# A change to a kernel

A Trainium2 kernel in raw Bass. Each change is traced through the code before it is run; then its result is given, and at the end why.

## The inputs

From the reference program:

~~~python
kernel_name = 'mk_conv_preact_d2_conv_nhwc768_r4_8ce5f4'
~~~

The reference program's inputs, by name, type and shape:

~~~text
x: float32 [1, 16, 16, 192]
L0_conv_w_qkv: float32 [576, 192]
L0_conv_b_qkv: float32 [576]
L0_conv_w_pool_q: float32 [3, 3, 1, 16]
L0_conv_w_pool_k: float32 [3, 3, 1, 16]
L0_conv_w_pool_v: float32 [3, 3, 1, 16]
L0_conv_g_q: float32 [16]
L0_conv_b_q: float32 [16]
L0_conv_g_k: float32 [16]
L0_conv_b_k: float32 [16]
L0_conv_g_v: float32 [16]
L0_conv_b_v: float32 [16]
L0_conv_rel_pos_h: float32 [127, 16]
L0_conv_rel_pos_w: float32 [127, 16]
L0_conv_w_proj: float32 [192, 192]
L0_conv_b_proj: float32 [192]
L1_conv_qkv_w: float32 [192, 576]
L1_conv_qkv_b: float32 [576]
L1_conv_FacTu_w: float32 [192, 16]
L1_conv_q_facts_w: float32 [16, 16]
L1_conv_v_facts_w: float32 [16, 16]
L1_conv_FacTv_w: float32 [16, 192]
L1_conv_rel_pos_h: float32 [95, 16]
L1_conv_rel_pos_w: float32 [95, 16]
L1_conv_proj_w: float32 [192, 192]
L1_conv_proj_b: float32 [192]
~~~

## The kernel

This version passes the check below. Parts that the changes do not touch are left out, as marked.

~~~python
from contextlib import ExitStack
import concourse.bass as bass
from concourse import mybir
F32 = mybir.dt.float32
F32R = mybir.dt.float32r
ALU = mybir.AluOpType
ACT = mybir.ActivationFunctionType
AXX = mybir.AxisListType.X
SIDE = 16
TOK = SIDE * SIDE
DIM = 192
HEADS = 12
HD = DIM // HEADS
HALF = DIM // 2
GROUP = 6
QT = TOK // 128
HG = HEADS // 4
PAIRS = HEADS // 2
PARITY = (slice(0, 64), slice(64, 128))
REL = 2 * SIDE - 1
PADDED = SIDE + 2
TAPS = 9
EPS = 1e-5
D_SPLIT = 5
A, B, D, C, E = range(5)
PARTS = {
# ... lines 27 to 32 left out
ROWS = {A: 128, B: 128, D: 128, C: 128, E: 64}
ID0, CEN0, AVG0, SUM0 = 0, 128, 256, 384
STACK0, STACKC0 = SUM0 + 128, SUM0 + 192
NCST = STACKC0 + 64
ROUNDS = (TAPS + 1) // 2
# ... lines 38 to 40 left out
MASK = 63
GRP0 = 65
YB0 = GRP0 + HALF
NVEC = YB0 + 2
def q_place(h):
    return (A, h) if h < 8 else (D, h - 8)
def k_place(h):
    return (B, h) if h < 8 else (D, h - 4)
def attention_blocks(nc, x_t, w_qkv0, w_qkv1, consts, hots, vectors, neg_hot, rel, lora, biases, v_bias1, w_proj, out_t):
    with ExitStack() as ctx:
        def sb(name, shape, dt=F32):
            return ctx.enter_context(nc.sbuf_tensor(name, shape, dt))
        def sem(name):
            return ctx.enter_context(nc.semaphore(name))
        def sems(name):
            return [sem(f"{name}_{b}") for b in range(2)]
        xs = [sb(f"x_{i}", [HALF + 1, 2, TOK]) for i in range(2)]
# ... lines 58 to 67 left out
        w1 = sb("w1", [HALF, 2, 3 * DIM])
# ... lines 69 to 77 left out
        lo_w = sb("lo_w", [64, 2 * DIM + 64])
        add_w = sb("add_w", [HALF + 1, 2, HALF])
        lo_t = sb("lo_t", [64, DIM])
# ... lines 81 to 84 left out
        warm = sb("warm", [128, 128], mybir.dt.bfloat16)
# ... lines 86 to 111 left out
        bank = [ctx.enter_context(nc.psum_tensor(f"bank{i}", [128, 512], F32)) for i in range(8)]
        ring = [bank[1], bank[4], bank[6], bank[0]]
        key_banks = [bank[2], bank[3], bank[2], bank[3]] * 2 + [bank[2], bank[3], bank[4], bank[0]]
        pick_banks = {(0, 0): (bank[6], bank[0]), (0, 1): (bank[2],), (0, 2): (bank[5], bank[5]),
                      (1, 0): (bank[6], bank[0]), (1, 1): (bank[5], bank[3]), (1, 2): (bank[5], bank[5])}
        mt_ps = bank[2][0:66, 0:TOK]
        y_ps = [bank[7][0:HALF, 0:TOK], bank[6][0:HALF, 0:TOK]]
        rows_ps = [bank[7][:, 0:DIM], bank[6][:, 0:DIM]]
        o_ps = [bank[i][:, 0:TOK] for i in (5, 1, 5)]
        sum_ps = [bank[i][:, 0:TOK] for i in (5, 1, 3)]
        qkv_ps = [bank[i][:, 0:TOK] for i in range(5)]
        qkv1_ps = [bank[i][:, 0:TOK] for i in (0, 3, 2)]
        cen_ps = {t: bank[i][:, 0:TOK] for t, i in ((A, 0), (B, 2), (D, 5), (C, 7), (E, 7))}
        acc_ps = {A: (bank[6], bank[7]), C: (bank[7], bank[3])}
        var_ps = {t: bank[i][:, c:c + TOK] for t, i, c in ((A, 1, 0), (B, 1, 0), (D, 5, TOK), (C, 7, TOK), (E, 7, TOK))}
        turn_ps, group_ps, v_ps = {C: bank[7], E: bank[7]}, bank[4][0:HALF], bank[7]
        ident = cst[:, ID0:ID0 + 128]
        centre = cst[:, CEN0:CEN0 + 128]
        average = cst[:, AVG0:AVG0 + 128]
        group_avg = vec[0:HALF, GRP0:GRP0 + HALF]
        sum_sel = cst[:, SUM0:SUM0 + 128]
        ident_stack = cst[:, STACK0:STACK0 + 64]
        centre_stack = cst[:, STACKC0:STACKC0 + 64]
        d_x = sems("d_x")
        d_w0, d_wv, d_cst, d_vec, d_w1 = map(sem, ("d_w0", "d_wv", "d_cst", "d_vec", "d_w1"))
        d_nhot, d_rel, d_lora, d_vb, d_wp = map(sem, ("d_nhot", "d_rel", "d_lora", "d_vb", "d_wp"))
        d_hot = sem("d_hot")
        d_bias = sem("d_bias")
        add_set = sem("add_set")
        x_ones = sem("x_ones")
        d_out = sem("d_out")
        warm_set = sem("warm_set")
        zeroed = sem("zeroed")
        mx_zeroed = sem("mx_zeroed")
# ... lines 146 to 154 left out
        lora_t = sem("lora_t")
        lora_c = sem("lora_c")
        lora_w = sem("lora_w")
        w1_set = sem("w1_set")
# ... lines 159 to 167 left out
        logged = sem("logged")
        rstd_set = sem("rstd_set")
        scaled = sem("scaled")
        full_set = sem("full_set")
        v_turned = sem("v_turned")
        gn_stat, gn_mom, gn_in = map(sems, ("gn_stat", "gn_mom", "gn_in"))
# ... lines 174 to 178 left out
        hi_set, lo_set = sems("hi_set"), sems("lo_set")
        picked = sems("picked")
        moved_q, moved_k = sems("moved_q"), sems("moved_k")
# ... lines 182 to 191 left out
        keyed = sems("keyed")
        exped = sems("exped")
        weighed = sems("weighed")
        o_copied = sems("o_copied")
        summed = sems("summed")
        s_logged, s_rec = sems("s_logged"), sems("s_rec")
        normed = sems("normed")
        y_done = sems("y_done")
        x_set = sem("x_set")
        out_ready = sems("out_ready")
        order0 = [A, B, D, C, E]
        order1 = [A, B, D]
        cen_order = [A, B, D, C, E]
        n_cen = {t: i + 1 for i, t in enumerate(cen_order)}
        place3 = {A: 0, B: 1, D: 2}
        n_padded = {t: i + 1 for i, t in enumerate(order0)}
        def unit_rel_dst(g, r, low):
            return r2[64 * r + 32 * low:64 * r + 32 * low + 32, 2 * g:2 * g + 2, :]
        pick_order = [[(0, 0), (0, 1), (1, 0), (2, 0), (2, 1)],
                      [(0, 0), (0, 1), (1, 0), (1, 1), (2, 0), (2, 1)]]
        def n_picked(b, g, n):
            return pick_order[b].index((g, n)) + 1
        def n_moved_k(b, g):
            return sum((k, 1) in pick_order[b] for k in range(g + 1))
        def ring_bank(g, n):
            return ring[(6 * g + n) % 4]
        def unit_rel_src(g, r):
            return ring_bank(g, r)[0:32, :].rearrange("p (n j) -> p j n", j=2)
        lora_ps = [bank[i][0:HALF, 0:2 * DIM].rearrange("p (t n) -> p t n", t=2) for i in (5, 5)]
        block = ctx.enter_context(nc.Block())
        @block.sync
        def _(sp):
            sp.dma_start(xs[0][0:HALF, 0, :], x_t[0:HALF, :]).then_inc(d_x[0], 16)
            sp.dma_start(w0[:, :, 0:2 * DIM], w_qkv0.rearrange("(t p) n -> p t n", p=HALF)[:, :, 0:2 * DIM]).then_inc(d_w0, 16)
            sp.dma_start(w0[:, :, 2 * DIM:], w_qkv0.rearrange("(t p) n -> p t n", p=HALF)[:, :, 2 * DIM:]).then_inc(d_wv, 16)
            sp.dma_start(relt[:], rel).then_inc(d_rel, 16)
            sp.dma_start(w1[:], w_qkv1.rearrange("(t p) n -> p t n", p=HALF)).then_inc(d_w1, 16)
            sp.dma_start(vb1[:], v_bias1).then_inc(d_vb, 16)
            sp.dma_start(add_w[HALF:HALF + 1].rearrange("p t n -> p (t n)"), biases).then_inc(d_bias, 16)
            sp.wait_ge(lo_set[0], 2)
            for j in range(2):
                t, i = k_place(4 + 2 * j)
                for k, part in enumerate((hi, lo, hi, lo)):
                    sp.dma_start(k2[k:128:4, 2 + j, :].bitcast(F32),
                                 part[16 * i:16 * i + 32, place3[t], :].bitcast(F32)).then_inc(k_rows, 16)
            sp.wait_ge(full_set, n_cen[A])
            sp.wait_ge(mx_zeroed, 3)
            for h in range(8):
                sp.dma_start(q_res[32 * (h % 4):32 * (h % 4) + HD, h // 4, :], full[HD * h:HD * h + HD, A, :]).then_inc(q_own, 16)
            sp.wait_ge(full_set, n_cen[D])
            for n in range(8):
                first = 32 * (n % 4) + HD + 1
                sp.dma_start(q_res[first:first + 8, n // 4, :], full[8 * n:8 * n + 8, D, :]).then_inc(q_own, 16)
            for q in range(QT):
                sp.wait_ge(out_ready[q], 1)
                sp.dma_start(out_t[q * 128:(q + 1) * 128, :], rows_out[:, q, :]).then_inc(d_out, 16)
            sp.wait_ge(d_out, 32)
        @block.gpsimd
        def _(pool):
            pool.memset(warm[:], 0.0).then_inc(warm_set, 1)
            pool.memset(pad[:], 0.0).then_inc(zeroed, 1)
            pool.memset(rel_w[:, 0::2, :, 16:32].bitcast(F32), 0.0)
            pool.memset(rel_w[:, 1::2, :, 0:16].bitcast(F32), 0.0).then_inc(rel_zeroed, 1)
            pool.memset(pick[:].bitcast(F32), 0.0).then_inc(zeroed, 1)
            pool.memset(ones[:], 1.0)
            pool.memset(va[:], 0.0).then_inc(zeroed, 1)
            pool.wait_ge(zeroed, 3)
            pool.memset(va[:, :, :, HD:HD + 1], 1.0).then_inc(ones_set, 1)
            pool.wait_ge(id_set, 2)
            pool.dma_start(hot2[:], hots).then_inc(d_hot, 16)
            pool.memset(mx[:].bitcast(F32), 0.0).then_inc(mx_zeroed, 1)
            pool.memset(mt[:].bitcast(F32), 0.0).then_inc(mx_zeroed, 1)
            pool.memset(q_res[:], 0.0).then_inc(mx_zeroed, 1)
            pool.wait_ge(d_cst, 16)
            ident_two = bass.AP(ident.tensor, ident.offset, [[ident.ap[0][0], HALF], [0, 2], [1, HALF]])
            pool.tensor_copy(add_w[0:HALF], ident_two).then_inc(add_set, 1)
            pool.wait_ge(add_set, 1)
            pool.wait_ge(rel_split, 1)
            pool.wait_ge(mx_zeroed, 2)
            def windows(b):
                for k in (2 * b, 2 * b + 1):
                    row = relt_s[:, k, 0:1]
                    src = bass.AP(row.tensor, row.offset, [list(row.ap[0]), [1, SIDE], [1, SIDE]])
                    first = 16 * (k % 2)
                    pool.tensor_scalar(rel_w[:, k, :, first:first + 16], src, HD ** 0.5, None, ALU.mult).then_inc(rel_set, 1)
            windows(0)
            def convolve_pool(t, s, first, taps_before, sums_before):
                r = ROWS[t]
                acc = conv_p[0:r, s, :]
                for i, k in enumerate(range(first, TAPS)):
                    src = pad[0:r, t, k // 3:k // 3 + SIDE, k % 3:k % 3 + SIDE]
                    w = vec[0:r, TAP0 + 9 * t + k:TAP0 + 9 * t + k + 1]
                    if i == 0:
                        pool.tensor_scalar(acc.rearrange("p (a c) -> p a c", a=SIDE), src, w, None, ALU.mult).then_inc(p_sum, 1)
                    else:
                        if i >= 3:
                            pool.wait_ge(p_sum, sums_before + i - 1)
                        tap = tap_p[0:r, i % 2, :]
                        pool.tensor_scalar(tap.rearrange("p (a c) -> p a c", a=SIDE), src, w, None, ALU.mult).then_inc(p_tap, 1)
                        pool.wait_ge(p_tap, taps_before + i)
                        pool.wait_ge(p_sum, sums_before + i)
                        pool.tensor_tensor(acc, acc, tap, ALU.add).then_inc(p_sum, 1)
            pool.wait_ge(rel_set, 2)
            pool.wait_ge(padded, n_padded[D])
            convolve_pool(D, 0, D_SPLIT, 0, 0)
            pool.wait_ge(padded, n_padded[E])
            pool.wait_ge(p_sum, TAPS - D_SPLIT)
            convolve_pool(E, 1, 0, TAPS - D_SPLIT - 1, TAPS - D_SPLIT)
            pool.wait_ge(p_sum, 2 * TAPS - D_SPLIT)
            windows(1)
        @block.scalar
        def _(act):
            act.preload_act_table_set("natural_log_exp_and_others")
            act.dma_start(xs[0][0:HALF, 1, :], x_t[HALF:DIM, :]).then_inc(d_x[1], 16)
            act.dma_start(vec[:], vectors).then_inc(d_vec, 16)
            act.dma_start(cst[:], consts).then_inc(d_cst, 16)
            act.dma_start(lo_w[:], lora).then_inc(d_lora, 16)
            act.dma_start(nhot[:], neg_hot).then_inc(d_nhot, 16)
            act.dma_start(wp[:], w_proj).then_inc(d_wp, 16)
            def group_rstd(b):
                act.wait_ge(gn_var[b], 1)
                act.activation(glog[:], gvar[:], ACT.Ln).then_inc(gn_log[b], 1)
                act.wait_ge(gn_log[b], 1)
                act.activation(grstd[:], glog[:], ACT.Exp, scale=-0.5).then_inc(gn_rstd[b], 1)
            def tile_stats(t):
                r, n = ROWS[t], n_cen[t]
                act.wait_ge(centred, n)
                act.activation(sq[0:r, t, :], cen_ps[t][0:r], ACT.Square).then_inc(squared, 1)
            def tile_rstd(t):
                r, n = ROWS[t], n_cen[t]
                act.wait_ge(varied, n)
                act.activation(lnl[0:r, t, :], var_ps[t][0:r], ACT.Ln, bias=vec[0:r, MASK + 1:MASK + 2]).then_inc(logged, 1)
                act.wait_ge(logged, n)
                act.activation(rstd[0:r, t, :], lnl[0:r, t, :], ACT.Exp, scale=-0.5).then_inc(rstd_set, 1)
            def move_q(b, g):
                act.wait_ge(picked[b], n_picked(b, g, 0))
                act.activation(q2[:, 2 * g:2 * g + 2, :], pick_banks[b, g][0][:, :].rearrange("p (j n) -> p j n", j=2),
                               ACT.Copy).then_inc(moved_q[b], 1)
            def move_k(b, g):
                act.wait_ge(picked[b], n_picked(b, g, 1))
                act.activation(k2[:, 2 * g:2 * g + 2, :], pick_banks[b, g][1][:, :].rearrange("p (j n) -> p j n", j=2),
                               ACT.Copy).then_inc(moved_k[b], 1)
            def rel_high(b, g, r):
                act.wait_ge(rel_done[b], 2 * g + r + 1)
                act.activation(unit_rel_dst(g, r, 0), unit_rel_src(g, r), ACT.Copy).then_inc(rel_h[b], 1)
            def copy_maxima(b, g):
                act.wait_ge(max_t[b], g + 1)
                if b == 0 and g == 0:
                    act.wait_ge(mx_zeroed, 2)
                act.activation(mt[0:66, g, :], mt_ps, ACT.Copy).then_inc(max_c[b], 1)
            def exponentials(b, h):
                act.wait_ge(keyed[b], h + 1)
                act.activation(pt[:, h, :, :], key_banks[h][:, :].rearrange("p (k n) -> p k n", k=QT),
                               ACT.Exp, scale=HD ** -0.5).then_inc(exped[b], 1)
            def o_copy(b, g):
                act.wait_ge(weighed[b], g + 1)
                act.activation(os_[:, g, :], o_ps[g], ACT.Copy).then_inc(o_copied[b], 1)
            def group_tail(b, g):
                act.wait_ge(summed[b], g + 1)
                act.activation(slog[:, g, :], sum_ps[g], ACT.Ln).then_inc(s_logged[b], 1)
                act.wait_ge(s_logged[b], g + 1)
                act.activation(srec[:, g, :], slog[:, g, :], ACT.Exp, scale=-1.0).then_inc(s_rec[b], 1)
            def first_stage(b, between={}):
                move_q(b, 0)
                if 0 in between:
                    between[0]()
                rel_high(b, 0, 0)
                rel_high(b, 0, 1)
                move_k(b, 0)
            def stage(b, s, between={}):
                g = s - 1
                rel_high(b, s, 0)
                copy_maxima(b, g)
                rel_high(b, s, 1)
                if 0 in between:
                    between[0]()
                exponentials(b, 4 * g)
                exponentials(b, 4 * g + 1)
                if g >= 1:
                    o_copy(b, g - 1)
                if 1 in between:
                    between[1]()
                exponentials(b, 4 * g + 2)
                if 2 in between:
                    between[2]()
                exponentials(b, 4 * g + 3)
                if 3 in between:
                    between[3]()
            def last_stage(b):
                group_tail(b, HG - 3)
                copy_maxima(b, HG - 1)
                o_copy(b, HG - 2)
                if b == 0:
                    tile_rstd(E)
                exponentials(b, 4 * (HG - 1))
                exponentials(b, 4 * (HG - 1) + 1)
                exponentials(b, 4 * (HG - 1) + 2)
                exponentials(b, 4 * (HG - 1) + 3)
                if b == 0:
                    v_to_tokens_e()
                group_tail(b, HG - 2)
                group_tail(b, HG - 1)
            def copy_lora():
                act.wait_ge(lora_t, 1)
                act.activation(lo_t[:], bank[5][0:64, 0:DIM], ACT.Copy).then_inc(lora_c, 1)
            def set_picks(*versions):
                act.wait_ge(zeroed, 2)
                idv = ident.rearrange("p (i c) -> p i c", i=8)
                for v, copies in versions:
                    for k in copies:
                        act.activation(pick[:, v, :, k:64:4], idv, ACT.Copy).then_inc(picks_set, 1)
            def pad_tile(i):
                t = order0[i]
                r = ROWS[t]
                act.wait_ge(projected[0], i + 1)
                act.wait_ge(d_vec, 16)
                act.activation(pad[0:r, t, 1:1 + SIDE, 1:1 + SIDE],
                               qkv_ps[i][0:r].rearrange("p (a c) -> p a c", a=SIDE), ACT.Identity,
                               bias=vec[0:r, BQKV0 + t:BQKV0 + t + 1]).then_inc(padded, 1)
            def q_tap_matrices():
                act.wait_ge(d_cst, 16)
                for k in range(TAPS):
                    act.activation(taps_m[:, 0, k, :], ident_stack, ACT.Copy,
                                   scale=vec[:, TAP0 + 9 * A + k:TAP0 + 9 * A + k + 1]).then_inc(qtaps_set, 1)
            def halves(t):
                for r in range(2):
                    act.wait_ge(convolved, 2 * (A, C).index(t) + r + 1)
                    act.activation(conv_q[:, r, :], acc_ps[t][r][:, 0:TOK], ACT.Copy).then_inc(halves_out, 1)
            def high(t):
                act.wait_ge(full_set, n_cen[t])
                act.activation(hi[:, place3[t], :], full[:, t, :], ACT.Copy).then_inc(hi_set[0], 1)
            def v_to_tokens_e():
                act.wait_ge(v_turned, 2)
                act.wait_ge(ones_set, 1)
                act.activation(va[:, :, 8:12, 0:HD],
                               turn_ps[E][:, 0:QT * HD * 4].rearrange("p (q h c) -> p q h c", q=QT, c=HD), ACT.Copy).then_inc(v_set[0], 1)
            group_rstd(0)
            act.wait_ge(d_vec, 16)
            q_tap_matrices()
            act.wait_ge(zeroed, 1)
            pad_tile(0)
            pad_tile(1)
            set_picks((0, (0, 1)), (1, (2, 3)), (2, (0, 2)), (3, (1, 3)))
            halves(A)
            pad_tile(2)
            tile_stats(A)
            pad_tile(3)
            tile_rstd(A)
            tile_stats(B)
            copy_lora()
            high(A)
            tile_rstd(B)
            pad_tile(4)
            def b_and_c():
                high(B)
                halves(C)
            first_stage(0, {0: b_and_c})
            move_q(0, 1)
            tile_stats(D)
            tile_stats(C)
            tile_rstd(D)
            def q_and_c():
                move_q(0, 2)
                tile_rstd(C)
            stage(0, 1, {0: lambda: high(D), 1: q_and_c})
            stage(0, 2, {3: lambda: tile_stats(E)})
            last_stage(0)
            group_rstd(1)
            def high1(t):
                i = order1.index(t)
                act.wait_ge(projected[1], i + 1)
                act.activation(hi[:, place3[t], :], qkv1_ps[i], ACT.Identity,
                               bias=vec[:, BQKV1 + place3[t]:BQKV1 + place3[t] + 1]).then_inc(hi_set[1], 1)
            high1(A)
            high1(B)
            first_stage(1)
            move_q(1, 1)
            move_k(1, 1)
            high1(D)
            stage(1, 1, {0: lambda: move_q(1, 2)})
            stage(1, 2)
            last_stage(1)
            act.wait_ge(y_done[1], 2)
            act.activation(rows_out[:, 1, :], rows_ps[1], ACT.Copy).then_inc(out_ready[1], 1)
        @block.vector
        def _(dve):
            def stream(b, t):
                return xs[b][0:HALF, t, :]
            def group_norm_in(b):
                for t in range(2):
                    if b == 0:
                        dve.wait_ge(d_x[t], 16)
                    if b == 1:
                        dve.wait_ge(y_done[0], t + 1)
                        dve.scalar_tensor_tensor(out=stream(1, t), in0=y_ps[t], scalar=vec[0:HALF, YB0 + t:YB0 + t + 1],
                                                 in1=stream(0, t), op0=ALU.add, op1=ALU.add).then_inc(x_set, 1)
                        dve.wait_ge(x_set, t + 1)
                    dve.bn_stats(stats[:, t, :], stream(b, t)).then_inc(gn_stat[b], 1)
                    if b == 1:
                        dve.wait_ge(gn_stat[b], t + 1)
                        dve.bn_aggr(mom[:, t, :], stats[:, t, :]).then_inc(gn_mom[b], 1)
                for t in range(2):
                    if b == 0:
                        dve.wait_ge(gn_stat[b], t + 1)
                        dve.bn_aggr(mom[:, t, :], stats[:, t, :]).then_inc(gn_mom[b], 1)
                dve.wait_ge(gn_mom[b], 2)
                dve.tensor_tensor(sums[:], mom[:, :, 0], mom[:, :, 0], ALU.mult).then_inc(gn_in[b], 1)
                if b == 1:
                    add_lora(0)
# ... lines 501 to 512 left out
            def normalise(t):
                r, n = ROWS[t], n_cen[t]
                dve.wait_ge(rstd_set, n)
                dve.tensor_tensor(nrm[0:r, t, :], cen_ps[t][0:r], rstd[0:r, t, :], ALU.mult).then_inc(scaled, 1)
                dve.wait_ge(scaled, n)
                dve.tensor_scalar(full[0:r, t, :], nrm[0:r, t, :], vec[0:r, LNG0 + t:LNG0 + t + 1],
                                  vec[0:r, LNB0 + t:LNB0 + t + 1], ALU.mult, ALU.add).then_inc(full_set, 1)
            def move_k(b, g):
                dve.wait_ge(picked[b], n_picked(b, g, 1))
                dve.tensor_copy(k2[:, 2 * g:2 * g + 2, :], pick_banks[b, g][1][:, :].rearrange("p (j n) -> p j n", j=2)).then_inc(moved_k[b], 1)
            def rel_low(b, g, r):
                dve.wait_ge(rel_h[b], 2 * g + r + 1)
                dve.tensor_tensor(unit_rel_dst(g, r, 1), unit_rel_src(g, r), unit_rel_dst(g, r, 0).bitcast(F32),
                                  ALU.subtract).then_inc(rel_l[b], 1)
            def maximum(b, h):
                dve.wait_ge(scored[b], h + 1)
                if b == 0 and h == 0:
                    dve.wait_ge(mx_zeroed, 1)
                dve.tensor_reduce(mx[:, h // 4, :, 64 * (h % 2) + h % 4 // 2], ring_bank(h // 4, 2 + h % 4)[:, :].rearrange("p (q n) -> p q n", q=QT),
                                  AXX, ALU.max).then_inc(maxed[b], 1)
            def o_norm(b, g):
# ... lines 534 to 542 left out
                else:
                    scaled_o.then_inc(normed[b], 1)
            def stage(b, s, between={}):
                rel_low(b, s, 0)
                if 2 in between:
                    between[2]()
                rel_low(b, s, 1)
                if 0 in between:
                    between[0]()
                maximum(b, 4 * s)
                maximum(b, 4 * s + 1)
                if 1 in between:
                    between[1]()
                maximum(b, 4 * s + 2)
                maximum(b, 4 * s + 3)
            dve.memset(xs[1][HALF:HALF + 1], 1.0).then_inc(x_ones, 1)
            group_norm_in(0)
            group_norm_out(0)
            dve.wait_ge(d_cst, 16)
            dve.wait_ge(d_vec, 16)
            for k in range(TAPS):
                dve.tensor_scalar(taps_m[:, 1, k, :], ident_stack, vec[:, TAP0 + 9 * C + k:TAP0 + 9 * C + k + 1], None,
# ... lines 565 to 586 left out
            def add_lora(k):
                dve.wait_ge(d_w1, 16)
                dve.wait_ge(lora_w, k + 1)
                for_w = w1[:, :, 2 * DIM * k:2 * DIM * k + DIM]
                dve.tensor_tensor(for_w, lora_ps[k], for_w, ALU.add).then_inc(w1_set, 1)
            def low(t):
                i = place3[t]
                dve.wait_ge(hi_set[0], i + 1)
                dve.tensor_tensor(lo[:, i, :], full[:, t, :], hi[:, i, :].bitcast(F32), ALU.subtract).then_inc(lo_set[0], 1)
            dve.wait_ge(d_nhot, 16)
            dve.tensor_copy(ident_r[:], ident).then_inc(id_set, 1)
# ... lines 598 to 603 left out
            def k_in():
                normalise(B)
                taps(D, 3, 4)
                low(B)
            def v_to_tokens():
                dve.wait_ge(ones_set, 1)
                dve.wait_ge(v_turned, 1)
                dve.tensor_copy(va[:, :, 0:8, 0:HD],
                                turn_ps[C][:, 0:QT * HD * 8].rearrange("p (q h c) -> p q h c", q=QT, c=HD)).then_inc(v_set[0], 1)
# ... lines 613 to 629 left out
            def low1(t):
                i = order1.index(t)
                dve.wait_ge(hi_set[1], i + 1)
                dve.scalar_tensor_tensor(out=lo[:, place3[t], :], in0=qkv1_ps[i],
                                         scalar=vec[:, BQKV1 + place3[t]:BQKV1 + place3[t] + 1],
                                         in1=hi[:, place3[t], :].bitcast(F32), op0=ALU.add, op1=ALU.subtract).then_inc(lo_set[1], 1)
            def v_in():
                dve.wait_ge(d_vb, 16)
                dve.wait_ge(v_proj, 1)
                for q in range(QT):
                    dve.tensor_tensor(va[:, q, :, 0:HD],
                                      v_ps[:, q * DIM:(q + 1) * DIM].rearrange("p (h c) -> p h c", h=HEADS),
                                      vb1[:].rearrange("p (h c) -> p h c", h=HEADS), ALU.add).then_inc(v_set[1], 1)
            low1(A)
            low1(B)
            stage(1, 0)
            low1(D)
            v_in()
            stage(1, 1)
            move_k(1, 2)
            stage(1, 2)
            o_norm(1, HG - 3)
            o_norm(1, HG - 2)
            o_norm(1, HG - 1)
            dve.wait_ge(y_done[1], 1)
            dve.tensor_copy(rows_out[:, 0, :], rows_ps[0]).then_inc(out_ready[0], 1)
        @block.tensor
        def _(pe):
            warm_row = warm[:, 0:1]
            warm_again = bass.AP(warm_row.tensor, warm_row.offset, [list(warm_row.ap[0]), [0, 4], [1, 128]])
            def warm_up(n, to=bank[6]):
                for _ in range(n):
                    pe.matmul(to[:, :], warm[:], warm_again, start=True, stop=True)
            def group_sums(b):
                pe.wait_ge(gn_in[b], 1)
                if b == 0:
                    pe.wait_ge(d_vec, 16)
                pe.matmul(group_ps[:, 0:4], group_avg, mom[:].rearrange("p t k -> p (t k)"), start=True, stop=False)
                pe.matmul(group_ps[:, 1:4:2], group_avg, sums[:], start=False, stop=True).then_inc(gn_sum[b], 1)
            def project(b, i, t, w):
                for n, (p, col, width) in enumerate(PARTS[t]):
                    for k in range(2):
                        if i == 0:
                            pe.wait_ge(xn_set[b], k + 1)
                            if b == 1:
                                pe.wait_ge(w1_set, 1)
                        mm = pe.matmul((qkv_ps if b == 0 else qkv1_ps)[i][p:p + width, :], w[:, k, col:col + width], xn[:, k, :],
                                       start=(k == 0), stop=(k == 1))
                mm.then_inc(projected[b], 1)
            def convolve(t, v, first, last):
                if first == 0:
                    pe.wait_ge(padded, n_padded[t])
                    if t == C:
                        pe.wait_ge(halves_out, 2)
                        pe.wait_ge(padded, n_padded[C])
                for k in range(2 * first, min(2 * last, TAPS)):
                    pe.wait_ge(vtaps_set if v else qtaps_set, k + 1)
                    out = PARITY[k % 2]
                    for r, rows in enumerate(PARITY):
                        mm = pe.matmul(acc_ps[t][r][out, 0:TOK], taps_m[rows, v, k, :],
                                       pad[rows, t, k // 3:k // 3 + SIDE, k % 3:k % 3 + SIDE],
                                       start=(k < 2), stop=(k >= TAPS - 2), skip_group_check=True)
                        if k == TAPS - 1:
                            mm.then_inc(convolved, 1)
            def centre_halves(t):
                for r, rows in enumerate(PARITY):
                    pe.wait_ge(halves_out, 2 * (A, C).index(t) + r + 1)
                    mm = pe.matmul(cen_ps[t][rows], centre_stack, conv_q[:, r, :], start=True, stop=True)
                mm.then_inc(centred, 1)
            def variance(t):
                r = ROWS[t]
                pe.wait_ge(squared, n_cen[t])
                pe.matmul(var_ps[t][0:r, :], average[0:r, 0:r], sq[0:r, t, :], start=True, stop=True).then_inc(varied, 1)
            def centre_tile(t):
                r = ROWS[t]
                if t == B:
                    pe.wait_ge(conv_step[0], TAPS)
                    pe.wait_ge(padded, n_padded[D])
                    parts = [conv[:, 0, :]]
                elif t == D:
                    pe.wait_ge(full_set, n_cen[A])
                    pe.wait_ge(lora_c, 1)
                    pe.wait_ge(conv_step[1], D_SPLIT + 1)
                    parts = [conv[:, 1, :]]
                else:
                    pe.wait_ge(p_sum, 2 * TAPS - D_SPLIT)
                    pe.wait_ge(v_set[0], 1)
                    parts = [conv_p[0:64, 1, :]]
                for n, part in enumerate(parts):
                    mm = pe.matmul(cen_ps[t][0:r], centre[0:r, 0:r], part, start=(n == 0), stop=(n == len(parts) - 1))
                mm.then_inc(centred, 1)
            def turn(t):
                r = ROWS[t]
                pe.wait_ge(full_set, n_cen[t])
                for q in range(QT):
                    mm = pe.transpose(turn_ps[t][:, q * r:(q + 1) * r], full[0:r, t, q * 128:(q + 1) * 128],
                                      ident[0:r, 0:r])
                mm.then_inc(v_turned, 1)
            def ring_free(b, g, n):
                if n < 4:
                    g, n = g - 1, n + 2
                else:
                    n -= 4
                if g < 0:
                    if n >= 4:
                        pe.wait_ge((moved_q, moved_k)[n - 4][b], 1)
                elif n < 2:
                    pe.wait_ge(rel_l[b], 2 * g + n + 1)
                else:
                    pe.wait_ge(maxed[b], 4 * g + n - 1)
            def pick_unit(b, g, n):
                place, v = ((q_place, 0), (k_place, 2))[n]
                if (b, g) != (1, 1):
                    pe.wait_ge(lo_set[b], 3 if g == 2 else n + 1)
                    pe.wait_ge(picks_set, 8)
                if g == 2:
                    if b == 0:
                        pe.wait_ge(full_set, n_cen[D])
                    if b == 1 and n == 0:
                        pe.wait_ge(moved_q[b], 2)
                    if n == 1:
                        pe.wait_ge(moved_q[b], 3)
                for j in range(2):
                    t, i = place(4 * g + 2 * j)
                    dst = pick_banks[b, g][n][:, j * TOK:(j + 1) * TOK]
                    pe.matmul(dst, pick[:, v, i:i + 2, :], hi[:, place3[t], :], start=True, stop=False)
                    mm = pe.matmul(dst, pick[:, v + 1, i:i + 2, :], lo[:, place3[t], :], start=False, stop=True)
                mm.then_inc(picked[b], 1)
            def rel_units(b, g):
                pe.wait_ge(moved_q[b], g + 1)
                if g == 0:
                    pe.wait_ge(rel_set, 2 * b + 2)
                ring_free(b, g, 0)
                ring_free(b, g, 1)
                if b == 0 and g == 0:
                    pe.wait_ge(padded, 5)
                heads = [q2[rows, 2 * g:2 * g + 2, :].rearrange("p j (y x) -> p y x j", x=SIDE) for rows in PARITY]
                out = [ring_bank(g, r)[:, :].rearrange("p (y x j) -> p y x j", j=2, x=SIDE) for r in range(2)]
                for y in range(SIDE):
                    for r, rows in enumerate(PARITY):
                        pe.matmul(out[r][0:32, y], rel_w[rows, 2 * b, SIDE - 1 - y, :], heads[r][:, y],
                                  start=(y == 0), stop=False, skip_group_check=True)
                for x in range(SIDE):
                    for r, rows in enumerate(PARITY):
                        mm = pe.matmul(out[r][0:32, :, x], rel_w[rows, 2 * b + 1, SIDE - 1 - x, :], heads[r][:, :, x],
                                       start=False, stop=True, skip_group_check=True)
                        if x == SIDE - 1:
                            mm.then_inc(rel_done[b], 1)
            def score_pair(b, g, j):
                pair = 2 * g + j
                if j == 0:
                    pe.wait_ge(rel_l[b], 2 * g + 2)
                    if (g, 1) in pick_order[b]:
                        pe.wait_ge(moved_k[b], n_moved_k(b, g))
                    else:
                        pe.wait_ge(k_rows, 8 * 16)
# ... lines 786 to 788 left out
                for q in range(QT):
                    cols = slice(q * 128, q * 128 + 128)
                    for part in range(2):
                        for r, rows in enumerate(PARITY):
                            mm = pe.matmul(ring_bank(g, 2 + 2 * j + r)[:, q * TOK:(q + 1) * TOK], (q2, r2)[part][rows, pair, cols],
                                           hot2[rows, :] if part else k2[rows, pair, :], start=(part == 0), stop=(part == 1))
                            if q == QT - 1 and part == 1:
                                mm.then_inc(scored[b], 1)
            def turn_maxima(b, g):
                pe.wait_ge(maxed[b], 4 * g + 4)
                if b == 0 and g == 0:
                    pe.wait_ge(id_set, 2)
                if b == 1 and g == 0:
                    pe.wait_ge(lo_set[1], 3)
                    pe.wait_ge(moved_k[1], 2)
                if g >= 1:
                    pe.wait_ge(exped[b], 4 * g - 1)
                for q in range(QT):
                    mm = pe.matmul(mt_ps[:, q * 128:(q + 1) * 128], mx[:, g, q, :], ident_r[:],
                                   start=True, stop=True)
                mm.then_inc(max_t[b], 1)
            def pair_by_key(b, g, j):
                pair, h = 2 * g + j, 4 * g + 2 * j
                if j == 0:
                    pe.wait_ge(max_c[b], g + 1)
                if h >= 1 and (g, j) != (HG - 1, 1):
                    pe.wait_ge(exped[b], h)
                for k in range(QT):
                    cols = slice(k * 128, k * 128 + 128)
                    for part in range(3):
                        for r, rows in enumerate(PARITY):
                            weights = (k2[rows, pair, cols], hot2[rows, cols], nhot_r[rows, j, :])[part]
                            moving = (q2[rows, pair, :], r2[rows, pair, :], mt[rows, g, :])[part]
                            mm = pe.matmul(key_banks[h + r][:, k * TOK:(k + 1) * TOK], weights, moving,
                                           start=(part == 0), stop=(part == 2))
                            if k == QT - 1 and part == 2:
                                mm.then_inc(keyed[b], 1)
            def weigh(b, g):
                pe.wait_ge(exped[b], 4 * g + 4)
                pe.wait_ge(v_set[b], 1 if b == 0 and g < HG - 1 else 2)
                if g == 0:
                    pe.wait_ge(moved_k[b], n_moved_k(b, HG - 1))
                if g == HG - 1:
                    pe.wait_ge(s_logged[b], 1)
                for k in range(QT):
                    for j in range(4):
                        mm = pe.matmul(o_ps[g][32 * j:32 * j + 32, :], va[:, k, 4 * g + j, :], pt[:, 4 * g + j, k, :],
                                       start=(k == 0), stop=(k == QT - 1), skip_group_check=True)
                mm.then_inc(weighed[b], 1)
            def spread_sums(b, g):
                pe.wait_ge(o_copied[b], g + 1)
                pe.matmul(sum_ps[g], sum_sel, os_[:, g, :], start=True, stop=True).then_inc(summed[b], 1)
            first_y = [[True, True]]
            def onto_y(b, t, weights, moving, stop=False):
                mm = pe.matmul(y_ps[t], weights, moving, start=first_y[b][t], stop=stop, skip_group_check=True)
                first_y[b][t] = False
                return mm
            def out_project(b, g, t):
                pe.wait_ge(normed[b], g + 1)
                pe.wait_ge(d_wp, 16)
                if b == 0 and g == 0:
                    if t == 0:
                        pe.wait_ge(v_set[0], 2)
                    else:
                        pe.wait_ge(maxed[0], 4 * (HG - 1) + 1)
                if b == 0:
                    mm = onto_y(b, t, wp[:, b, g, t * HALF:(t + 1) * HALF], on[:, g, :], stop=(g == HG - 1))
                else:
                    mm = pe.matmul(rows_ps[t], on[:, g, t * 128:(t + 1) * 128], wp[:, b, g, :], start=False,
                                   stop=(g == HG - 1), skip_group_check=True)
                if g == HG - 1:
                    mm.then_inc(y_done[b], 1)
            def direct_sums(b, g):
                pe.wait_ge(exped[b], 4 * g + 4)
                pe.wait_ge(zeroed, 3)
                for k in range(QT):
                    for j in range(4):
                        mm = pe.matmul(sum_ps[g][32 * j:32 * j + 32, :], ones[:, 0:32], pt[:, 4 * g + j, k, :],
                                       start=(k == 0), stop=(k == QT - 1), skip_group_check=True)
                mm.then_inc(summed[b], 1)
            def first_stage(b, between={}):
                pick_unit(b, 0, 0)
                if 0 in between:
                    between[0]()
                rel_units(b, 0)
                pick_unit(b, 0, 1)
                if b == 0:
                    pick_unit(0, 1, 0)
                if 1 in between:
                    between[1]()
                score_pair(b, 0, 0)
                score_pair(b, 0, 1)
                if 2 in between:
                    between[2]()
            def stage(b, s, between={}):
                g = s - 1
                rel_units(b, s)
                if 0 in between:
                    between[0]()
                turn_maxima(b, g)
                if 1 in between:
                    between[1]()
                pair_by_key(b, g, 0)
                if 2 in between:
                    between[2]()
                score_pair(b, s, 0)
                score_pair(b, s, 1)
                if 3 in between:
                    between[3]()
                pair_by_key(b, g, 1)
                if 4 in between:
                    between[4]()
                if g >= 1:
                    spread_sums(b, g - 1)
                if 5 in between:
                    between[5]()
            def add_input(t):
                pe.wait_ge(add_set, 1)
                pe.wait_ge(d_bias, 16)
                pe.wait_ge(x_ones, 1)
                pe.wait_ge(x_set, 2)
                pe.wait_ge(v_set[1], 2)
                if t == 1:
                    pe.wait_ge(maxed[1], 4 * (HG - 1) + 1)
                for n in range(2):
                    pe.matmul(rows_ps[t][:, n * HALF:(n + 1) * HALF], xs[1][:, n, t * 128:(t + 1) * 128],
                              add_w[:, n, :], start=(n == 0), stop=False, skip_group_check=True)
            def last_stage(b):
                g = HG - 1
                if b == 1:
                    add_input(1)
                turn_maxima(b, g)
                weigh(b, g - 1)
                if b == 0:
                    variance(E)
                pair_by_key(b, g, 0)
                pair_by_key(b, g, 1)
                spread_sums(b, g - 1)
                if b == 0:
                    turn(E)
                out_project(b, 0, 1)
                if b == 1:
                    out_project(b, 0, 0)
                direct_sums(b, g)
                weigh(b, g)
                if b == 0:
                    out_project(b, 0, 0)
                    out_project(b, 1, 0)
                    out_project(b, 2, 0)
                    out_project(b, 1, 1)
                else:
                    out_project(b, 1, 0)
                    out_project(b, 1, 1)
                    out_project(b, 2, 0)
                out_project(b, 2, 1)
            def lora_first():
                pe.wait_ge(d_lora, 16)
                for k in range(2):
                    mm = pe.matmul(bank[5][32 * k:32 * k + 32, 0:DIM], lo_w[0:16, 2 * DIM + 32 * k:2 * DIM + 32 * k + 32],
                                   lo_w[0:16, 0:DIM], start=True, stop=True, skip_group_check=True)
                mm.then_inc(lora_t, 1)
            def lora_second(k):
                pe.wait_ge(lora_c, 1)
                if k == 1:
                    pe.wait_ge(w1_set, 1)
                for t in range(2):
                    rows = slice(32 * k, 32 * k + 16)
                    mm = pe.matmul(lora_ps[k][:, t, :], lo_t[rows, t * HALF:(t + 1) * HALF], lo_w[rows, DIM:2 * DIM],
                                   start=True, stop=True)
                mm.then_inc(lora_w, 1)
            pe.wait_ge(warm_set, 1)
            warm_up(9)
            group_sums(0)
            warm_up(4)
            lora_first()
            warm_up(1)
            pe.wait_ge(d_w0, 16)
            project(0, 0, A, w0)
            project(0, 1, B, w0)
            convolve(A, 0, 0, ROUNDS)
            project(0, 2, D, w0)
            centre_halves(A)
            pe.wait_ge(d_wv, 16)
            project(0, 3, C, w0)
            variance(A)
            centre_tile(B)
            project(0, 4, E, w0)
            variance(B)
            def turn_c():
                turn(C)
                warm_up(2, bank[6])
            def ring_and_warm():
                ring_free(0, 2, 0)
                warm_up(1, bank[1])
            def d_and_c():
                centre_tile(D)
                centre_halves(C)
            def squares():
                variance(D)
                variance(C)
            convolve(C, 1, 0, 3)
            first_stage(0, {0: lambda: convolve(C, 1, 3, ROUNDS), 1: d_and_c, 2: squares})
            stage(0, 1, {3: lambda: pick_unit(0, 2, 0), 4: ring_and_warm})
            stage(0, 2, {1: lambda: pick_unit(0, 2, 1), 2: turn_c, 3: lambda: weigh(0, 0), 5: lambda: centre_tile(E)})
            last_stage(0)
            lora_second(0)
            warm_up(2, bank[2])
            group_sums(1)
            lora_second(1)
            warm_up(3, bank[2])
            project(1, 0, A, w1)
            project(1, 1, B, w1)
            def project_v(q):
                pe.wait_ge(w1_set, 2)
                for k in range(2):
                    mm = pe.matmul(v_ps[:, q * DIM:(q + 1) * DIM], xn[:, k, q * 128:(q + 1) * 128],
                                   w1[:, k, 2 * DIM:3 * DIM], start=(k == 0), stop=(k == 1))
                if q == 1:
                    mm.then_inc(v_proj, 1)
            def second_picks():
                project_v(1)
                pick_unit(1, 1, 0)
                pick_unit(1, 1, 1)
            def last_q():
                pick_unit(1, 2, 0)
            def last_k():
                pick_unit(1, 2, 1)
                add_input(0)
            first_stage(1, {0: lambda: project_v(0), 1: second_picks, 2: lambda: project(1, 2, D, w1)})
            stage(1, 1, {1: last_q, 4: last_k})
            stage(1, 2, {1: lambda: weigh(1, 0)})
            last_stage(1)
def shape_constants(np):
    cst = np.zeros((128, NCST), np.float32)
    r = np.arange(128)
    same = (r[:, None] // HD == r[None, :] // HD).astype(np.float32) / HD
    cst[:, ID0:ID0 + 128] = np.eye(128, dtype=np.float32)
    cst[:, CEN0:CEN0 + 128] = np.eye(128, dtype=np.float32) - same
# ... lines 1027 to 1031 left out
    cst[:, STACK0:STACK0 + 64] = np.tile(cst[:64, ID0:ID0 + 64], (2, 1))
    cst[:, STACKC0:STACKC0 + 64] = np.tile(cst[:64, CEN0:CEN0 + 64], (2, 1))
# ... lines 1034 to 1043 left out
def kernel(**inputs):
# ... lines 1045 to 1050 left out
    for t, parts in PARTS.items():
        for n, (p, col, width) in enumerate(parts):
# ... lines 1053 to 1055 left out
            vec[p:p + width, TAP0 + 9 * t:TAP0 + 9 * t + TAPS] = np.tile(taps.T, (rep, 1))
            vec[p:p + width, BQKV0 + t] = a["L0_conv_b_qkv"][col:col + width]
            vec[p:p + width, LNG0 + t] = np.tile(a[f"L0_conv_g_{name}"], rep)
            vec[p:p + width, LNB0 + t] = np.tile(a[f"L0_conv_b_{name}"], rep)
# ... lines 1060 to 1064 left out
    for k, name in enumerate(("L0_conv_rel_pos_h", "L0_conv_rel_pos_w", "L1_conv_rel_pos_h", "L1_conv_rel_pos_w")):
        rel[:, k] = np.tile(np.repeat(a[name][REL - 1::-1].T, 4, axis=0), (2, 1))
# ... lines 1067 to 1089 left out
    args = [nc.dram_tensor(k, v.shape, F32, kind="ExternalInput").ap() for k, v in arrays.items()]
    out = nc.dram_tensor("out_t", (TOK, DIM), F32, kind="ExternalOutput").ap()
# ... lines 1092 to 1096 left out
~~~

## The check

Each version is built for the chip and then run in the instruction-level simulator with its race detector on. The run must end, and the outputs must be finite and agree with the reference within bounds. A version can fail by a data race, a semaphore race, a deadlock, NaN or inf, wrong values, a read of memory that it has not written, or a refusal by the build. The simulator fills memory that was never written with NaN and refuses most reads of bytes that still belong to an earlier tile.

## Change 1, to the kernel above

~~~diff
--- before.py
+++ after.py
@@ -120,7 +120,7 @@
         o_ps = [bank[i][:, 0:TOK] for i in (5, 1, 5)]
         sum_ps = [bank[i][:, 0:TOK] for i in (5, 1, 3)]
         qkv_ps = [bank[i][:, 0:TOK] for i in range(5)]
-        qkv1_ps = [bank[i][:, 0:TOK] for i in (0, 3, 2)]
+        qkv1_ps = [bank[i][:, 0:TOK] for i in (0, 3, 3)]
         cen_ps = {t: bank[i][:, 0:TOK] for t, i in ((A, 0), (B, 2), (D, 5), (C, 7), (E, 7))}
         acc_ps = {A: (bank[6], bank[7]), C: (bank[7], bank[3])}
         var_ps = {t: bank[i][:, c:c + TOK] for t, i, c in ((A, 1, 0), (B, 1, 0), (D, 5, TOK), (C, 7, TOK), (E, 7, TOK))}
@@ -132,8 +132,7 @@
         sum_sel = cst[:, SUM0:SUM0 + 128]
         ident_stack = cst[:, STACK0:STACK0 + 64]
         centre_stack = cst[:, STACKC0:STACKC0 + 64]
-        d_x = sems("d_x")
-        d_w0, d_wv, d_cst, d_vec, d_w1 = map(sem, ("d_w0", "d_wv", "d_cst", "d_vec", "d_w1"))
+        d_x, d_w0, d_wv, d_cst, d_vec, d_w1 = map(sem, ("d_x", "d_w0", "d_wv", "d_cst", "d_vec", "d_w1"))
         d_nhot, d_rel, d_lora, d_vb, d_wp = map(sem, ("d_nhot", "d_rel", "d_lora", "d_vb", "d_wp"))
         d_hot = sem("d_hot")
         d_bias = sem("d_bias")
@@ -221,7 +220,7 @@
         block = ctx.enter_context(nc.Block())
         @block.sync
         def _(sp):
-            sp.dma_start(xs[0][0:HALF, 0, :], x_t[0:HALF, :]).then_inc(d_x[0], 16)
+            sp.dma_start(xs[0][0:HALF], x_t.rearrange("(t p) n -> p t n", p=HALF)).then_inc(d_x, 16)
             sp.dma_start(w0[:, :, 0:2 * DIM], w_qkv0.rearrange("(t p) n -> p t n", p=HALF)[:, :, 0:2 * DIM]).then_inc(d_w0, 16)
             sp.dma_start(w0[:, :, 2 * DIM:], w_qkv0.rearrange("(t p) n -> p t n", p=HALF)[:, :, 2 * DIM:]).then_inc(d_wv, 16)
             sp.dma_start(relt[:], rel).then_inc(d_rel, 16)
@@ -302,7 +301,6 @@
         @block.scalar
         def _(act):
             act.preload_act_table_set("natural_log_exp_and_others")
-            act.dma_start(xs[0][0:HALF, 1, :], x_t[HALF:DIM, :]).then_inc(d_x[1], 16)
             act.dma_start(vec[:], vectors).then_inc(d_vec, 16)
             act.dma_start(cst[:], consts).then_inc(d_cst, 16)
             act.dma_start(lo_w[:], lora).then_inc(d_lora, 16)
@@ -393,7 +391,7 @@
                 group_tail(b, HG - 1)
             def copy_lora():
                 act.wait_ge(lora_t, 1)
-                act.activation(lo_t[:], bank[5][0:64, 0:DIM], ACT.Copy).then_inc(lora_c, 1)
+                act.activation(lo_t[:], bank[5][0:64, TOK:TOK + DIM], ACT.Copy).then_inc(lora_c, 1)
             def set_picks(*versions):
                 act.wait_ge(zeroed, 2)
                 idv = ident.rearrange("p (i c) -> p i c", i=8)
@@ -438,7 +436,6 @@
             pad_tile(3)
             tile_rstd(A)
             tile_stats(B)
-            copy_lora()
             high(A)
             tile_rstd(B)
             pad_tile(4)
@@ -451,6 +448,7 @@
             tile_stats(C)
             tile_rstd(D)
             def q_and_c():
+                copy_lora()
                 move_q(0, 2)
                 tile_rstd(C)
             stage(0, 1, {0: lambda: high(D), 1: q_and_c})
@@ -478,9 +476,9 @@
             def stream(b, t):
                 return xs[b][0:HALF, t, :]
             def group_norm_in(b):
+                if b == 0:
+                    dve.wait_ge(d_x, 16)
                 for t in range(2):
-                    if b == 0:
-                        dve.wait_ge(d_x[t], 16)
                     if b == 1:
                         dve.wait_ge(y_done[0], t + 1)
                         dve.scalar_tensor_tensor(out=stream(1, t), in0=y_ps[t], scalar=vec[0:HALF, YB0 + t:YB0 + t + 1],
@@ -661,10 +659,11 @@
                 for _ in range(n):
                     pe.matmul(to[:, :], warm[:], warm_again, start=True, stop=True)
             def group_sums(b):
-                pe.wait_ge(gn_in[b], 1)
+                pe.wait_ge(gn_mom[b], 2)
                 if b == 0:
                     pe.wait_ge(d_vec, 16)
                 pe.matmul(group_ps[:, 0:4], group_avg, mom[:].rearrange("p t k -> p (t k)"), start=True, stop=False)
+                pe.wait_ge(gn_in[b], 1)
                 pe.matmul(group_ps[:, 1:4:2], group_avg, sums[:], start=False, stop=True).then_inc(gn_sum[b], 1)
             def project(b, i, t, w):
                 for n, (p, col, width) in enumerate(PARTS[t]):
@@ -708,7 +707,6 @@
                     parts = [conv[:, 0, :]]
                 elif t == D:
                     pe.wait_ge(full_set, n_cen[A])
-                    pe.wait_ge(lora_c, 1)
                     pe.wait_ge(conv_step[1], D_SPLIT + 1)
                     parts = [conv[:, 1, :]]
                 else:
@@ -749,6 +747,7 @@
                         pe.wait_ge(moved_q[b], 2)
                     if n == 1:
                         pe.wait_ge(moved_q[b], 3)
+                        pe.wait_ge(lora_c, 1)
                 for j in range(2):
                     t, i = place(4 * g + 2 * j)
                     dst = pick_banks[b, g][n][:, j * TOK:(j + 1) * TOK]
@@ -799,7 +798,6 @@
                 if b == 0 and g == 0:
                     pe.wait_ge(id_set, 2)
                 if b == 1 and g == 0:
-                    pe.wait_ge(lo_set[1], 3)
                     pe.wait_ge(moved_k[1], 2)
                 if g >= 1:
                     pe.wait_ge(exped[b], 4 * g - 1)
@@ -811,6 +809,8 @@
                 pair, h = 2 * g + j, 4 * g + 2 * j
                 if j == 0:
                     pe.wait_ge(max_c[b], g + 1)
+                    if b == 1 and g == 0:
+                        pe.wait_ge(lo_set[1], 3)
                 if h >= 1 and (g, j) != (HG - 1, 1):
                     pe.wait_ge(exped[b], h)
                 for k in range(QT):
@@ -943,8 +943,9 @@
                 out_project(b, 2, 1)
             def lora_first():
                 pe.wait_ge(d_lora, 16)
+                pe.wait_ge(logged, n_cen[D])
                 for k in range(2):
-                    mm = pe.matmul(bank[5][32 * k:32 * k + 32, 0:DIM], lo_w[0:16, 2 * DIM + 32 * k:2 * DIM + 32 * k + 32],
+                    mm = pe.matmul(bank[5][32 * k:32 * k + 32, TOK:TOK + DIM], lo_w[0:16, 2 * DIM + 32 * k:2 * DIM + 32 * k + 32],
                                    lo_w[0:16, 0:DIM], start=True, stop=True, skip_group_check=True)
                 mm.then_inc(lora_t, 1)
             def lora_second(k):
@@ -960,8 +961,8 @@
             warm_up(9)
             group_sums(0)
             warm_up(4)
-            lora_first()
-            warm_up(1)
+            for _ in range(3):
+                pe.matmul(bank[6][:, 0:128], warm[:], warm[:], start=True, stop=True)
             pe.wait_ge(d_w0, 16)
             project(0, 0, A, w0)
             project(0, 1, B, w0)
@@ -988,7 +989,7 @@
                 variance(C)
             convolve(C, 1, 0, 3)
             first_stage(0, {0: lambda: convolve(C, 1, 3, ROUNDS), 1: d_and_c, 2: squares})
-            stage(0, 1, {3: lambda: pick_unit(0, 2, 0), 4: ring_and_warm})
+            stage(0, 1, {1: lora_first, 3: lambda: pick_unit(0, 2, 0), 4: ring_and_warm})
             stage(0, 2, {1: lambda: pick_unit(0, 2, 1), 2: turn_c, 3: lambda: weigh(0, 0), 5: lambda: centre_tile(E)})
             last_stage(0)
             lora_second(0)
@@ -1009,12 +1010,15 @@
                 project_v(1)
                 pick_unit(1, 1, 0)
                 pick_unit(1, 1, 1)
+            def third_tile():
+                pe.wait_ge(moved_k[1], 2)
+                project(1, 2, D, w1)
             def last_q():
                 pick_unit(1, 2, 0)
             def last_k():
                 pick_unit(1, 2, 1)
                 add_input(0)
-            first_stage(1, {0: lambda: project_v(0), 1: second_picks, 2: lambda: project(1, 2, D, w1)})
+            first_stage(1, {0: lambda: project_v(0), 1: second_picks, 2: third_tile})
             stage(1, 1, {1: last_q, 4: last_k})
             stage(1, 2, {1: lambda: weigh(1, 0)})
             last_stage(1)
~~~

### Trace

1. The diff in order.
 - `qkv1_ps[2]`: bank 2 becomes bank 3.
 - `d_x` becomes one semaphore. One sync DMA fills `xs[0][0:HALF]`, the scalar DMA goes, and the vector engine waits for 16 once.
 - `copy_lora` reads `bank[5][0:64, 256:448]` instead of columns 0:192. It moves from after `tile_stats(B)` into `q_and_c`.
 - `group_sums` waits `gn_mom[b] >= 2` first, and `gn_in[b]` before its second matmul.
 - `centre_tile(D)` loses `lora_c`. `pick_unit` gains `lora_c` under `g == 2`, `n == 1`.
 - `lo_set[1] >= 3` moves from `turn_maxima(1, 0)` to `pair_by_key(1, 0, 0)`.
 - `lora_first` waits `logged >= n_cen[D]`, writes columns 256:448 and moves to `stage(0, 1)` slot 1. Three 128-column matmuls to bank 6 replace the last warm-up.
 - `third_tile` waits `moved_k[1] >= 2` before projecting D.

2. Input load. The destination is [96, 2, 256], and `x_t` seen as `(t p) n -> p t n` has the same shape, with partitions in dim 0. The only increment on `d_x` is this 16, and the full 16 means all data has landed. `bn_stats` for t = 0 and t = 1 both follow that wait. Lines of `group_norm_out` are left out; its reads would sit later on the vector queue. Closed.

3. `group_sums`. The first matmul reads `mom`, written by two `bn_aggr` operations that each increment `gn_mom[b]`, so 2 covers both. The second reads `sums`, covered by `gn_in[b] >= 1`. Both matmuls stay adjacent in bank 4, with start=True then False. No other matmul enters between them.

4. Warm matmuls. `warm` is [128, 128] bf16 and the output is 128 columns of bank 6. They follow `warm_set`. Bank 6 is next written by `convolve(A)`, on the same engine and with start=True, and matmuls complete in program order. Legal and harmless.

5. Second-layer D tile in bank 3. Before it, bank 3 holds `qkv1_ps[1]`, then `pick_unit(1,1,1)`, whose result is moved by the scalar `move_k(1,1)`. Scalar increments of `moved_k[1]` are 1 for g = 0 and 2 for g = 1; the vector `move_k(1,2)` is the third and needs a later pick. So `moved_k[1] >= 2` names exactly the read of bank 3. Is there a cycle? That move needs `picked[1] >= 4`, and `second_picks` issues its matmuls before `third_tile`; the scalar queue reaches the move before `high1(D)`. No cycle.

6. After the projection, `high1(D)` reads bank 3, then `low1(D)` after `hi_set[1] >= 3`. The next writer of bank 3 is `key_banks[1]` in `pair_by_key(1,0,0)`, now behind `lo_set[1] >= 3`. `turn_maxima(1,0)` writes bank 2, which no longer holds the D tile. `last_q` sits between them and has its own `lo_set[1] >= 3`. The moved wait therefore closes this pair.

7. Lora product, the write. `lora_first` puts k = 0 on partitions 0:32 and k = 1 on 32:64, columns 256:448 of bank 5: 192 columns, within 512. Those columns held `var_ps[D]`. Scalar `logged` increments are A = 1, B = 2, D = 3, so `logged >= 3` says the Ln read of `var_ps[D]` has finished. `variance(D)` was issued in `squares`, before this stage, so the wait can be met.

8. Does another engine use bank 5 then? `normalise(D)` reads `cen_ps[D]`, bank 5 columns 0:256, on the vector engine, after `rstd_set >= 3`. `lora_first` needs `logged >= 3` and, through `turn_maxima(0,0)`, `maxed[0] >= 4`. Whether `normalise(D)` precedes `maximum(0,3)` on the vector queue lies in lines left out. The Trainium skill's PSUM page says two engines on one bank and quadrant collide even at different columns. This stays a possible conflict, not settled by printed lines.

9. Lora product, the read and the next overwrite. On PE, `stage(0, 1)` issues: `rel_units(0,1)`, `turn_maxima(0,0)`, `lora_first`, `pair_by_key(0,0,0)`, `score_pair(0,1,0)`, `score_pair(0,1,1)`, `pick_unit(0,2,0)`, `pair_by_key(0,0,1)`, `ring_and_warm`. The pick writes `pick_banks[0,2][0]`, which is bank 5. Its j = 0 covers columns 0:256 and j = 1 covers 256:512, all 128 partitions, with start=True. That overlaps the lora result at columns 256:448, partitions 0:64.

10. Which waits stand before that write? With b = 0, g = 2, n = 0 they are `lo_set[0] >= 3`, `picks_set >= 8` and `full_set >= 3`. The added `pe.wait_ge(lora_c, 1)` is inside `if n == 1:`, so it is not executed for n = 0. It first runs in `pick_unit(0,2,1)` in stage (0,2), after bank 5 has been overwritten.

11. Could another wait imply `lora_c`? On scalar the order in `stage(0,1)` is `rel_high(0,1,0)`, `copy_maxima(0,0)`, `rel_high(0,1,1)`, `high(D)`, exponentials 0 and 1, `copy_lora`, `move_q(0,2)`. `lo_set[0] >= 3` comes from `high(D)`, earlier than `copy_lora`. `max_c[0] >= 1` is earlier too, as is `rel_l[0] >= 4`, which rests on `rel_high(0,1,1)`. Lines 786 to 788 of `score_pair` are left out. Ring waits there would concern `maxed` or `rel_l`, and even an `exped[0] >= 2` would precede `copy_lora`. Any scalar increment after `move_q(0,2)` needs `picked[0] >= 4`, made by this very pick, so waiting on it would hang. On the printed lines nothing orders the copy's read with the pick's write.

12. Timing by hand. After `pair_by_key(0,0,0)` sets `keyed[0]` to 2, scalar must run two 512-column exponentials and then the copy. PE meanwhile runs two score pairs and proceeds into the pick. Either side may come first. If the pick wins, `lo_t` takes picked query values and `add_lora` adds a wrong product to `w1`, finite but wrong. A race detector needs no particular winner.

13. Weighing. Input load, group sums and the bank 3 reuse close. The bank 5 sharing with `normalise(D)` is possible but hidden. The unordered pair, scalar read of `bank[5][0:64, 256:448]` against PE write in `pick_unit(0,2,0)`, follows from printed lines on every schedule, and its guard sits in the wrong branch. No wait is left unmet, so the run would not hang first. The forecast is a data race, with wrong values only as its consequence.

Verdict before the run: it fails with a data race (chance of passing: 4 in 100).

### Result

The version failed with a data race.

~~~text
PsumBankConflict: PSUM bank conflict (core 0): PE WRITE(bank5) and the earlier DVE READ(bank5) both use PSUM bank 5, partitions 0-31, and nothing orders them: the earlier instruction is DVE instruction #52 and engine PE is only synchronized with DVE instructions through #51.
Prior Instruction I-515 : DVE TensorTensor wait:S[rstd_set]>=3 out=[dt.float32@nrm_set+512:[[1280, 128], [1, 256]]] in=[dt.float32@bank5_set:[[512, 128], [1, 256]], dt.float32@rstd_set+512:[[1280, 128], [1, 256]]] op=AluOpType.mult  update:S[scaled]++1
Current Instruction I-957 :  PE Matmult wait:S[logged]>=3 out=[dt.float32@bank5_set+256:[[512, 32], [1, 192]]] in=[dt.float32@lo_w_set:[[448, 16], [1, 192]], dt.float32@lo_w_set+384:[[448, 16], [1, 32]]] start_tensor_calc=True stop_tensor_calc=True tile_size=(32, 32) tile_position=(0, 0) 
~~~

## Trying a fix

Step 8 names this pair: I-957 is `lora_first`, released by `logged` 3; I-515 is `normalise(D)`, DVE #52, while PE is ordered only through #51. It needs `scaled >= n_cen[D]`. Steps 10 and 11 show the same slip before `pick_unit(0, 2, 0)`: `lora_c` must guard n == 0.

~~~diff
--- before.py
+++ after.py
@@ -744,9 +744,9 @@
                     if b == 0:
                         pe.wait_ge(full_set, n_cen[D])
+                        pe.wait_ge(lora_c, 1)
                     if b == 1 and n == 0:
                         pe.wait_ge(moved_q[b], 2)
                     if n == 1:
                         pe.wait_ge(moved_q[b], 3)
-                        pe.wait_ge(lora_c, 1)
                 for j in range(2):
                     t, i = place(4 * g + 2 * j)
@@ -945,4 +945,5 @@
                 pe.wait_ge(d_lora, 16)
                 pe.wait_ge(logged, n_cen[D])
+                pe.wait_ge(scaled, n_cen[D])
                 for k in range(2):
                     mm = pe.matmul(bank[5][32 * k:32 * k + 32, TOK:TOK + DIM], lo_w[0:16, 2 * DIM + 32 * k:2 * DIM + 32 * k + 32],
~~~

The third `scaled` increment belongs to DVE #52, so the product is written after that read. Instruction #52 needs only `rstd_set` 3, whose producers are issued earlier. The copy now precedes both picks into bank 5; its scalar predecessors need `keyed[0]` 2, issued by PE before the pick, so no cycle shows. The new risk is a left-out wait that closes one, or a hidden third conflict; both look small. Chance of passing: 89 in 100.

The patched version passed the check.

The run confirms that the check accepts both orders together; neither hunk ran alone, and the patched version was not run on a chip. The patch cures the reported pair, and its `lora_c` guard closes the pair of steps 9 to 11, which no run reported. The kept `logged` wait is now redundant. Given up are any overlap of `lora_first` with the multiply, and of the first bank 5 pick with the scalar copy.

## Why change 1 failed

The deciding rule is in the Trainium skill's PSUM page: a TensorE write and a VectorE read in one bank and quadrant collide even at disjoint columns, raising an error and mostly giving wrong reads. A chip is exposed whenever the two overlap in time (not run). The change's `logged` wait covers only the Ln read, not the multiply that follows it.

Before the change, `lora_first` ran ahead of the first projection, and `centre_tile(D)` waited for `lora_c` before writing bank 5.

The trace in hindsight. Step 13 rested the forecast on another pair than the reported one, so the kind of failure was right and the cause that came first was different. Step 8 had the reported pair and left it open because the DVE order is not printed.

The ranking in step 13, "possible but hidden", placed second the pair that was met first, since PE issues `lora_first` before the pick.

The pick fault of steps 9 to 11 holds on the printed lines, with lines 786 to 788 unseen; "on every schedule" in step 13 is firmer than that allows. No run reports it. The wrong values in step 12 are not run.

To carry over. When a matmul output moves into unused columns of a PSUM bank, list every other engine's access to that bank and quadrant, and check that the waits before the matmul order it after each earlier one. Then check that the guard for its reader stands before the first later write of that bank and quadrant, in the right branch.
